# A change to a kernel

A Trainium2 kernel in Tile for eight cores. Each change is traced through the code before it is run; then its result is given, and at the end why.

## The inputs

From the reference program:

~~~python
kernel_name = 'mk_decoder_preln_d1_seqx_r4_75b89a'
~~~

The reference program's inputs, by name, type and shape, before any split over the cores:

~~~text
x: bfloat16 [4, 512, 512]
ctx_1024: bfloat16 [4, 512, 256]
L0_attn_Wq: bfloat16 [512, 2048]
L0_attn_Wk: bfloat16 [512, 128]
L0_attn_Wv: bfloat16 [512, 128]
L0_attn_Wo: bfloat16 [2048, 512]
L0_xattn_in_proj_w: bfloat16 [512, 256]
L0_xattn_conv_w: bfloat16 [512, 1, 4]
L0_xattn_conv_b: bfloat16 [512]
L0_xattn_x_proj_w: bfloat16 [48, 512]
L0_xattn_dt_proj_w: bfloat16 [512, 16]
L0_xattn_dt_proj_b: bfloat16 [512]
L0_xattn_A_log: bfloat16 [512, 16]
L0_xattn_D: bfloat16 [512]
L0_ffn_gate_w: bfloat16 [32, 512]
L0_ffn_gate_bias: bfloat16 [32]
L0_ffn_fc1_w: bfloat16 [256, 512]
L0_ffn_fc2_w: bfloat16 [512, 256]
L0_ffn_w1: bfloat16 [32, 256, 256]
L0_ffn_w2: bfloat16 [32, 256, 256]
L0_ffn_shared_up_w: bfloat16 [1024, 512]
L0_ffn_shared_down_w: bfloat16 [512, 1024]
~~~

## The kernel

This version passes the check below.

~~~python
from contextlib import ExitStack
import numpy as np
import ml_dtypes
import concourse.bass as bass
from concourse import mybir
from concourse.libnrt import get_dma_mask_from_physical, logical_to_physical_core_id
F32 = mybir.dt.float32
BF = mybir.dt.bfloat16
F16 = mybir.dt.float16
I32 = mybir.dt.int32
AF = mybir.ActivationFunctionType
ALU = mybir.AluOpType
PSUM = bass.MemoryType.PSUM
POOL = mybir.EngineType.Pool
PAIR = ("core_a", "core_b")
ALL = ("core_a", "core_b", "hbm")
SCALE = float(1.0 / np.sqrt(128.0))
def input_shard_spec():
    return {
        "x": (PAIR, None, None),
        "ctx_1024": (PAIR, None, None),
        "L0_ffn_w1": (ALL, None, None),
        "L0_ffn_w2": (ALL, None, None),
        "L0_ffn_shared_up_w": (ALL, None),
        "L0_ffn_shared_down_w": (None, ALL),
    }
def _route(arm, peer):
    src = arm.logical
    dst = src - src % 8 + peer
    ps = logical_to_physical_core_id(src)
    pd = logical_to_physical_core_id(dst)
    return pd % 8, arm.pa.rid, get_dma_mask_from_physical(ps, pd)
def _consts():
    eye = np.eye(128, dtype=np.float32)
    mk = np.zeros((2, 128, 2, 128), np.float32)
    mk[0, :, 0] = eye
    mk[1, :, 1] = eye
    ic = np.zeros((128, 160), np.float32)
    ic[:, 0:128] = eye
    for n in range(32):
        ic[16 + n, 128 + n] = 1
        ic[80 + n, 128 + n] = 1
    return mk, ic
def _sz(dt):
    return 4 if dt == F32 else 2
def kernel(tc, ins, outs):
    nc = tc.nc
    out = outs[0]
    x = ins["x"]
    ctx = ins["ctx_1024"]
    W = {k.split("_", 2)[2] if k.startswith("L0_") else k: v for k, v in ins.items()}
    bf = ml_dtypes.bfloat16
    mk_np, ic_np = _consts()
    hS = nc.sync.partition_id() % 2
    own = bass.ds(hS, 1)
    oth = bass.ds(1 - hS, 1)
    hV = nc.vector.partition_id() % 2
    ownV = bass.ds(hV, 1)
    with ExitStack() as st:
        P = st.enter_context(tc.tile_pool(name="P", bufs=1))
        PS = st.enter_context(tc.tile_pool(name="PS", bufs=1, space=PSUM))
        DR = st.enter_context(tc.tile_pool(name="DR", bufs=1, space=bass.MemoryType.DRAM))
        nm = [0]
        def T(shape, dt, name, off, bufs=1):
            return P.tile(shape, dt, name=name, tag=name, bufs=bufs, offset=off)
        class Region:
            def __init__(self, base, size):
                self.p, self.end = base, base + size
            def __call__(self, shape, dt, name, bufs=1):
                n = _sz(dt) * int(np.prod(shape[1:]))
                n = (n + 31) // 32 * 32
                off = self.p
                self.p += n * bufs
                assert self.p <= self.end, (name, self.p, self.end)
                if bufs > 1:
                    return lambda: T(shape, dt, name, off, bufs)
                return T(shape, dt, name, off)
        def ps(tag, bufs, shape=(128, 512), dt=F32):
            nm[0] += 1
            return PS.tile(list(shape), dt, name=f"{tag}{nm[0]}", tag=tag, bufs=bufs)
        K = 1024
        base = [0]
        def region(size):
            size = int(size)
            r = base[0]
            base[0] += size
            return r, size
        cst = region(106.75 * K)
        rW, rA, rE, rM, rD, rX = (region(k * K) for k in (16, 16, 27, 10, 24, 8))
        C = Region(*cst)
        every = C([128, 8, 5120], BF, "every")
        gpar = C([128, 2, 2, 128], F32, "gpar")
        xdr = C([112, 512], F32, "xdr")
        gath = nc.dram_tensor("gath", [2, 8, 128, 512], BF).ap()
        cc = st.enter_context(
            tc.collective(
                replica_groups=[list(range(8))],
                shared_outs=[every[:], gpar[:], xdr[:], gath],
                sems=6,
            )
        )
        s_w, s_x, s_g, s_o = cc.sems[0], cc.sems[1], cc.sems[2:4], cc.sems[4:6]
        def cnt(src, dst):
            return bin(get_dma_mask_from_physical(
                logical_to_physical_core_id(src), logical_to_physical_core_id(dst)
            )).count("1")
        def pair_send(dst, srcs, sem, lat):
            for arm in tc.SwitchCoreId([POOL], n=128):
                r = arm.logical % 8
                tp, rid, mask = _route(arm, r ^ 1)
                cc.remote_dma(
                    dst, srcs[r % 2], remote_sem=sem, pid=tp, routing_id=rid, dma_engine_mask=mask
                )
                cc.wait_inc(sem, cnt(arm.logical ^ 1, arm.logical), acquire=[dst], expected_ns=lat)
        A = Region(rD[0] + 4 * K, 28 * K)
        D = Region(*rD)
        xnT = D([128, 4, 512], F16, "xnT")
        inw = A([128, 2, 256], BF, "inw")
        ctx_sb = A([128, 4, 256], BF, "ctx_sb")
        idc = C([128, 160], BF, "idc")
        xs = C([128, 2, 2, 512], BF, "xs")
        cw = C([128, 2, 4], BF, "cw")
        cb = C([128, 2], BF, "cb")
        xpw = A([48, 2, 128], BF, "xpw")
        dtw = C([128, 2, 112], BF, "dtw")
        dtb = C([128, 2], BF, "dtb")
        dpar = C([128, 2], BF, "dpar")
        alog = C([128, 2, 16], BF, "alog")
        wk = A([128, 4, 128], BF, "wk")
        wv = A([128, 4, 128], BF, "wv")
        nc.vector.memset(dtw[:], 0.0)
        blocks = lambda k, pat: W[k].rearrange(pat, two=2, p=128)[own]
        nc.scalar.dma_start(out=ctx_sb[:], in_=ctx[0].rearrange("(b p) m -> p b m", p=128))
        nc.scalar.dma_start(out=idc[:], in_=nc.inline_tensor(ic_np.astype(bf), name="c_id")[:, :])
        nc.sync.dma_start(out=inw[:], in_=blocks("in_proj_w", "(j two p) d -> two p j d"))
        nc.sync.dma_start(out=cw[:], in_=blocks("conv_w", "(j two p) o t -> two p j (o t)"))
        xv = x[0].rearrange("(j two p) d -> p j two d", two=2, p=128)
        for j in range(2):
            nc.scalar.dma_start(out=xs[:, j], in_=xv[:, j])
        nc.sync.dma_start(out=xpw[:], in_=blocks("x_proj_w", "r (j two p) -> two r j p"))
        nc.sync.dma_start(out=alog[:], in_=blocks("A_log", "(j two p) n -> two p j n"))
        nc.sync.dma_start(out=cb[:], in_=blocks("conv_b", "(j two p) -> two p j"))
        nc.sync.dma_start(out=dtw[:, :, 0:16], in_=blocks("dt_proj_w", "(j two p) r -> two p j r"))
        nc.sync.dma_start(out=dtb[:], in_=blocks("dt_proj_b", "(j two p) -> two p j"))
        nc.sync.dma_start(out=dpar[:], in_=blocks("D", "(j two p) -> two p j"))
        nc.sync.dma_start(out=wk[:], in_=W["Wk"].rearrange("(k p) e -> p k e", p=128))
        nc.sync.dma_start(out=wv[:], in_=W["Wv"].rearrange("(k p) e -> p k e", p=128))
        w1n = T([128, 4, 2, 256], BF, "w1n", rA[0] + 8 * K)
        w2n = T([128, 4, 2, 256], BF, "w2n", rA[0] + 12 * K)
        upn = T([128, 4, 128], BF, "upn", rA[0] + 5 * K)
        dnn = T([128, 4, 128], BF, "dnn", rA[0] + 6 * K)
        xn = T([128, 4, 512], F16, "xn", rE[0] + 18 * K)
        gb = C([128, 32], BF, "gb")
        mk = C([128, 2, 128], F32, "mk")
        WQ = W["Wq"].rearrange("(k p) e -> p k e", p=128)
        def wload(name, slot, src):
            t = T([128, 4, 512], BF, name, slot)
            nc.sync.dma_start(out=t[:], in_=src)
            return t
        WO = W["Wo"].rearrange("(k p) e -> p k e", p=128)
        nc.sync.dma_start(out=w1n[:], in_=W["w1"].rearrange("e (a p) l -> p e a l", p=128))
        nc.sync.dma_start(out=w2n[:], in_=W["w2"].rearrange("e (a p) l -> p e a l", p=128))
        nc.sync.dma_start(out=upn[:], in_=W["shared_up_w"].rearrange("p (k d) -> p k d", k=4))
        nc.sync.dma_start(out=dnn[:], in_=W["shared_down_w"].rearrange("(k p) i -> p k i", p=128))
        wqs = [wload(f"wq{k}", rW[0] + 4 * K * k, WQ[:, :, 512 * k : 512 * (k + 1)]) for k in (0, 1)]
        nc.sync.dma_start(out=gb[:], in_=W["gate_bias"][:].unsqueeze(0).to_broadcast([128, 32]))
        nc.sync.dma_start(out=mk[:], in_=nc.inline_tensor(mk_np, name="c_mk")[own])
        fc1T = C([128, 4, 256], BF, "fc1T")
        fc2T = C([128, 2, 512], BF, "fc2T")
        gwT = C([128, 4, 32], BF, "gwT")
        xdp = T([112, 512], F32, "xdp", rW[0] + 8 * K)
        st.enter_context(tc.manual_schedule(engines={
            mybir.EngineType.PE, mybir.EngineType.Activation, mybir.EngineType.DVE, POOL,
            mybir.EngineType.SP,
        }))
        V = nc.vector
        warm = T([128, 512], BF, "warm", rE[0] + 25 * K)
        V.memset(warm[:], 0.0)
        idb = idc[:, 0:128]
        idh = C([128, 128], F16, "idh")
        idf = C([128, 128], F32, "idf")
        cbf = C([128, 2], F32, "cbf")
        cwf = C([128, 2, 4], F32, "cwf")
        mhalf = C([128, 1], F32, "mhalf")
        V.memset(mhalf[:], -0.5)
        ctxT = [A([128, 512], BF, f"ctxT{m}") for m in range(2)]
        inT = A([128, 2, 256], BF, "inT")
        u = C([128, 2, 512], F32, "u")
        xh = A([128, 2, 515], BF, "xh")
        xl = A([128, 2, 515], BF, "xl")
        uh = A([128, 2, 512], BF, "uh")
        ul = A([128, 2, 512], BF, "ul")
        xpT = A([128, 2, 112], BF, "xpT")
        xd32 = A([112, 512], F32, "xd32")
        diag = A([128, 8, 128], BF, "diag")
        va = C([128, 4, 129], F16, "va")
        nc.gpsimd.memset(xh[:, :, 0:3], 0.0)
        nc.gpsimd.memset(xl[:, :, 0:3], 0.0)
        nc.gpsimd.memset(xpT[:], 0.0)
        nc.gpsimd.memset(va[:, :, 128:129], 1.0)
        def pe_busy(n):
            t = ps("y", 1)
            for _ in range(n):
                nc.tensor.matmul(t[:], lhsT=warm[:, 0:128], rhs=warm[:], start=True, stop=True)
        pe_busy(8)
        for m in range(2):
            t = ps("m", 3, (128, 512), BF)
            for b in range(4):
                nc.tensor.transpose(
                    t[:, b * 128 : (b + 1) * 128], ctx_sb[:, b, m * 128 : (m + 1) * 128], idb
                )
            (V.tensor_copy if m else nc.scalar.copy)(ctxT[m][:], t[:])
        t = ps("m", 3, (128, 2, 256), BF)
        for m in range(2):
            for b in range(2):
                nc.tensor.transpose(
                    t[:, m, b * 128 : (b + 1) * 128], inw[:, b, m * 128 : (m + 1) * 128], idb
                )
        V.tensor_copy(inT[:], t[:])
        pe_busy(4)
        xin = []
        for e in range(2):
            p = ps("bc", 2)
            xin.append(p)
            for k in range(2):
                nc.tensor.matmul(
                    p[:], lhsT=inT[:, k, e * 128 : (e + 1) * 128], rhs=ctxT[k][:],
                    start=(k == 0), stop=(k == 1),
                )
        pe_busy(2)
        V.tensor_copy(cwf[:], cw[:])
        nc.scalar.copy(xh[:, 0, 3:515], xin[0][:])
        nc.scalar.copy(xh[:, 1, 3:515], xin[1][:])
        for k in range(4):
            V.tensor_scalar(diag[:, k, :], idb, cwf[:, 0, k : k + 1], None, ALU.mult)
        nc.gpsimd.tensor_tensor(
            diag[:, 4:8], idb.unsqueeze(1).to_broadcast([128, 4, 128]),
            cwf[:, 1].unsqueeze(2).to_broadcast([128, 4, 128]), ALU.mult,
        )
        nc.gpsimd.tensor_copy(idf[:], idb)
        for e in range(2):
            V.tensor_tensor(xl[:, e, 3:515], xin[e][:], xh[:, e, 3:515], ALU.subtract)
        aexp = C([128, 2, 16], F32, "aexp")
        nc.scalar.activation(aexp[:], alog[:], AF.Exp)
        V.tensor_copy(cbf[:], cb[:])
        tx = ps("m", 3, (128, 2, 64), BF)
        for e in range(2):
            nc.tensor.transpose(tx[:, e, 0:48], xpw[:, e, :], idb[0:48, 0:48])
        qs = [ps("S", 2), ps("S", 2)]
        for e in range(2):
            i = 0
            for s in (xh, xl):
                for k in range(4):
                    nc.tensor.matmul(
                        qs[e][:], lhsT=diag[:, e * 4 + k, :], rhs=s[:, e, k : k + 512],
                        start=(i == 0), stop=(i == 7),
                    )
                    i += 1
            nc.scalar.activation(u[:, e, :], qs[e][:], AF.Silu, bias=cbf[:, e : e + 1])
        V.tensor_copy(xpT[:, :, 0:48], tx[:, :, 0:48])
        V.tensor_copy(xpT[:, :, 64:112], tx[:, :, 0:48])
        V.tensor_copy(idh[:], idb)
        f_s6 = C([128, 6], F32, "s6", 4)
        f_mv = C([128, 2], F32, "mv", 4)
        f_rs = C([128, 1], F32, "rs", 4)
        def ln_stats(src):
            s6, mv, rs = f_s6(), f_mv(), f_rs()
            V.bn_stats(s6[:], src)
            V.bn_aggr(mv[:], s6[:])
            V.tensor_scalar(mv[:, 1:2], mv[:, 1:2], 1e-5, None, ALU.add)
            nc.gpsimd.tensor_tensor(rs[:], mv[:, 1:2], mhalf[:], ALU.pow)
            return mv, rs
        LX = [(f_s6(), f_mv(), f_rs()) for _ in range(4)]
        for b in range(2):
            V.bn_stats(LX[b][0][:], xs[:, 0, b, :])
        dtT = C([112, 2, 128], BF, "dtT")
        for e in range(2):
            V.tensor_copy(uh[:, e, :], u[:, e, :])
            V.tensor_tensor(ul[:, e, :], u[:, e, :], uh[:, e, :], ALU.subtract)
            if e == 0:
                V.bn_stats(LX[2][0][:], xs[:, 1, 0, :])
        p = ps("m", 3)
        for e in range(2):
            for k, s in enumerate((uh, ul)):
                nc.tensor.matmul(
                    p[0:112, :], lhsT=xpT[:, e, :], rhs=s[:, e, :],
                    start=(e == 0 and k == 0), stop=(e == 1 and k == 1),
                )
        nc.scalar.copy(xdp[:], p[0:112, :])
        for arm in tc.SwitchCoreId([POOL], n=128):
            r = arm.logical % 8
            tp, rid, mask = _route(arm, r ^ 1)
            cc.remote_dma(xdr[:], xdp[:], remote_sem=s_x, pid=tp, routing_id=rid, dma_engine_mask=mask)
        V.bn_stats(LX[3][0][:], xs[:, 1, 1, :])
        V.tensor_copy(dtw[:, :, 64:80], dtw[:, :, 0:16])
        for s6, mv, rs in LX:
            V.bn_aggr(mv[:], s6[:])
        for s6, mv, rs in LX:
            V.tensor_scalar(mv[:, 1:2], mv[:, 1:2], 1e-5, None, ALU.add)
            nc.gpsimd.tensor_tensor(rs[:], mv[:, 1:2], mhalf[:], ALU.pow)
        mine = T([128, 5120], BF, "mine", rM[0])
        def ex_t(e):
            t = ps("m", 3, (128, 1024), BF)
            if e < 4:
                for kl in range(2):
                    for a in range(2):
                        for h, w in ((0, w1n), (512, w2n)):
                            nc.tensor.transpose(
                                t[:, h + kl * 256 + a * 128 : h + kl * 256 + (a + 1) * 128],
                                w[:, e, a, kl * 128 : (kl + 1) * 128], idb,
                            )
            else:
                for k in range(4):
                    nc.tensor.transpose(t[:, k * 128 : (k + 1) * 128], upn[:, k, :], idb)
                    nc.tensor.transpose(t[:, 512 + k * 128 : 512 + (k + 1) * 128], dnn[:, k, :], idb)
            return lambda eng: eng(mine[:, e * 1024 : (e + 1) * 1024], t[:])
        for e in (0, 1):
            ex_t(e)(nc.scalar.copy)
        t = ps("m", 3, (128, 2, 128), BF)
        for j in range(2):
            nc.tensor.transpose(t[0:112, j, :], dtw[:, j, :], idb)
        pe_busy(9)
        for arm in tc.SwitchCoreId([POOL], n=128):
            cc.wait_inc(s_x, cnt(arm.logical ^ 1, arm.logical), acquire=[xdr[:]], expected_ns=5000)
        for b in range(4):
            _, mv, rs = LX[b]
            V.tensor_scalar(
                xn[:, b, :], xs[:, b // 2, b % 2, :], mv[:, 0:1], rs[:], ALU.subtract, ALU.mult
            )
        V.tensor_copy(dtT[:], t[0:112, :, :])
        aneg = C([128, 2, 16], F32, "aneg")
        V.tensor_scalar(aneg[:], aexp[:], -1.0, None, ALU.mult)
        dtbf = C([128, 2], F32, "dtbf")
        V.tensor_copy(dtbf[:], dtb[:])
        dpf = C([128, 2], F32, "dpf")
        V.tensor_copy(dpf[:], dpar[:])
        for b in range(4):
            t = ps("m", 3, (128, 4, 128), F16)
            for k in range(4):
                nc.tensor.transpose(t[:, k, :], xn[:, b, k * 128 : (k + 1) * 128], idh[:])
            (V.tensor_copy if b % 2 else nc.scalar.copy)(xnT[:, :, b * 128 : (b + 1) * 128], t[:])
        kT = C([128, 512], F16, "kT")
        pk = ps("m", 3)
        for k in range(4):
            nc.tensor.matmul(pk[:], lhsT=wk[:, k, :], rhs=xnT[:, k, :], start=(k == 0), stop=(k == 3))
        pe_busy(6)
        xd = C([112, 512], BF, "xd")
        dt = T([128, 2, 512], F32, "dt", rX[0])
        dtu = T([128, 2, 512], F32, "dtu", rX[0] + 4 * K)
        E2 = Region(*rE)
        f_da = E2([128, 2, 256], F32, "da", 4)
        f_ss = E2([128, 2, 256], F32, "ss", 7)
        f_bs = E2([128, 1, 256], F32, "bs", 3)
        f_yt = lambda: T([128, 2, 256], F32, "yt", rE[0] + 8 * K + 14 * K + 3 * K)
        carry = C([128, 16, 2], F32, "carry")
        U = [dict() for _ in range(32)]
        y = [None, None]
        def lsl(i):
            c = i // 16
            return slice(c * 256, (c + 1) * 256)
        def sc_bc(i):
            u_ = [(0, i), (1, i - 2)]
            u_ = [(k, m) for k, m in u_ if 0 <= m < 32]
            bc = ps("bc", 2, (128, 2, 256))
            for k, m in u_:
                col = 128 + 16 * k + m % 16
                nc.tensor.matmul(
                    bc[:, k, :], lhsT=idc[0:112, col : col + 1].to_broadcast([112, 128]),
                    rhs=xd[:, lsl(m)], start=True, stop=True,
                )
            if i < 32:
                bs = f_bs()
                nc.scalar.copy(bs[:, 0, :], bc[:, 0, :])
                U[i]["bs"] = bs
            if i >= 2:
                U[i - 2]["c"] = bc
        def sc_da(i):
            da = f_da()
            U[i]["da"] = da
            for j in range(2):
                nc.scalar.activation(
                    da[:, j, :], dt[:, j, lsl(i)], AF.Exp, scale=aneg[:, j, i % 16 : i % 16 + 1]
                )
        def sc_db(i):
            ss = f_ss()
            U[i]["s"] = ss
            nc.gpsimd.tensor_tensor(
                ss[:], dtu[:, :, lsl(i)], U[i]["bs"][:].to_broadcast([128, 2, 256]), ALU.mult
            )
        f_pT = D([128, 4, 512], F16, "pT", 2)
        f_qT = D([128, 2, 256], F16, "qT", 2)
        f_o16 = D([128, 2, 2, 128], F16, "o16", 2)
        rcs = C([128, 32], F32, "rcs")
        rbad = C([128, 32], BF, "rbad")
        rbig = C([128, 32], BF, "rbig")
        nbf = C([1, 1], F32, "nbf")
        nbad = C([1, 1], I32, "nbad")
        mx = C([128, 1], F32, "mx")
        oTt = D([128, 16, 256], F16, "oT")
        H = [dict() for _ in range(8)]
        def at_q(hp, a):
            d = H[hp]
            wq = wqs[hp // 2]
            if a == 0:
                d["qp"] = ps("m", 3)
            p = d["qp"]
            for k in range(4):
                c = (hp % 2) * 256 + a * 128
                nc.tensor.matmul(
                    p[:, a * 256 : (a + 1) * 256], lhsT=wq[:, k, c : c + 128],
                    rhs=xqT[:, k, :, :], start=(k == 0), stop=(k == 3),
                )
            if a == 1:
                d["q"] = f_qT()
                nc.scalar.copy(d["q"][:], p[:].rearrange("p (a q) -> p a q", a=2))
        def at_s(hp, t4):
            d = H[hp]
            if t4 == 0:
                d["p"] = f_pT()
            s = ps("S", 2)
            nc.tensor.matmul(
                s[:], lhsT=kT[:, t4 * 128 : (t4 + 1) * 128], rhs=d["q"][:], start=True, stop=True
            )
            nc.scalar.activation(d["p"][:, t4, :], s[:], AF.Exp, scale=SCALE)
        def at_av(hp):
            d = H[hp]
            d["av"] = []
            for qb in range(2):
                av = ps("m", 3, (128, 2, 129))
                for a in range(2):
                    for t4 in range(4):
                        c = a * 256 + qb * 128
                        nc.tensor.matmul(
                            av[:, a, :], lhsT=d["p"][:, t4, c : c + 128], rhs=va[:, t4, :],
                            start=(t4 == 0), stop=(t4 == 3),
                        )
                d["av"].append(av)
        def at_norm(hp):
            d = H[hp]
            d["o"] = f_o16()
            for qb in range(2):
                rc = rcs[:, 4 * hp + 2 * qb : 4 * hp + 2 * qb + 2].unsqueeze(2)
                av = d["av"][qb]
                nc.vector.reciprocal(rc, av[:, :, 128:129])
                nc.vector.tensor_tensor(
                    d["o"][:, qb, :, :], av[:, :, 0:128], rc.to_broadcast([128, 2, 128]), ALU.mult
                )
        def at_t(hp):
            d = H[hp]
            t = ps("m", 3, (128, 4, 128), F16)
            for a in range(2):
                for qb in range(2):
                    nc.tensor.transpose(t[:, a * 2 + qb, :], d["o"][:, qb, a, :], idh[:])
            nc.scalar.copy(
                oTt[:, 2 * hp : 2 * hp + 2, :].rearrange("p a q -> p (a q)"),
                t[:].rearrange("p a q -> p (a q)"),
            )
        def sc_scan(i, j):
            ss, da = U[i]["s"], U[i]["da"]
            nc.vector.tensor_tensor_scan(
                ss[:, j, :], da[:, j, :], ss[:, j, :],
                0.0 if i < 16 else carry[:, i % 16, j : j + 1], ALU.mult, ALU.add,
            )
        def sc_carry(i):
            if i < 16:
                nc.gpsimd.tensor_copy(carry[:, i, :], U[i]["s"][:, :, 255])
        def sc_mul(i):
            ss = U[i]["s"]
            nc.vector.tensor_tensor(
                ss[:], ss[:], U[i]["c"][:, 1:2, :].to_broadcast([128, 2, 256]), ALU.mult
            )
        def sc_add(i):
            if i % (4 if i < 16 else 2):
                nc.gpsimd.tensor_tensor(U[i]["s"][:], U[i - 1]["s"][:], U[i]["s"][:], ALU.add)
        def sc_sum(i):
            w = 4 if i < 16 else 2
            if i % w == w - 1:
                n = i % 16
                if n == w - 1:
                    y[i // 16] = ps("y", 1, (128, 2, 256))
                nc.tensor.matmul(
                    y[i // 16][:], lhsT=idf[:], rhs=U[i]["s"][:], start=(n == w - 1), stop=(n == 15)
                )
        def step(i, extras, small=()):
            def few(k):
                for op in small[k] if small else ():
                    op()
            if i + 2 < 34:
                sc_bc(i + 2)
            if i + 2 < 32:
                sc_da(i + 2)
            if 0 <= i - 1 < 32:
                sc_carry(i - 1)
            if i + 1 < 32:
                sc_db(i + 1)
            if i < 32:
                sc_scan(i, 0)
            few(0)
            if i < 32:
                sc_scan(i, 1)
            few(1)
            if 0 <= i - 2 < 32:
                sc_add(i - 2)
            if 0 <= i - 1 < 32:
                sc_mul(i - 1)
            few(2)
            for f in extras:
                f()
            if 0 <= i - 3 < 32:
                sc_sum(i - 3)
        V.tensor_tensor(xd32[:], xdp[:], xdr[:], ALU.add)
        V.tensor_copy(xd[:], xd32[:])
        V.tensor_tensor(xd[64:112, :], xd32[64:112, :], xd[64:112, :], ALU.subtract)
        pdt = []
        for j in range(2):
            p = ps("m", 3)
            pdt.append(p)
            nc.tensor.matmul(p[:], lhsT=dtT[:, j, :], rhs=xd[:], start=True, stop=True)
        xqT = C([128, 4, 2, 128], F16, "xqT")
        for j in range(2):
            V.tensor_copy(
                xqT[:, :, j : j + 1, :],
                xnT[:].rearrange("p k (j two q) -> p k j two q", j=2, two=2)[:, :, j, ownV, :],
            )
        V.tensor_copy(kT[:], pk[:])
        nc.scalar.activation(dt[:, 0, :], pdt[0][:], AF.Softplus, bias=dtbf[:, 0:1])
        V.tensor_tensor(dtu[:, 0, :], dt[:, 0, :], u[:, 0, :], ALU.mult)
        sc_bc(0)
        nc.scalar.activation(dt[:, 1, :], pdt[1][:], AF.Softplus, bias=dtbf[:, 1:2])
        V.tensor_tensor(dtu[:, 1, :], dt[:, 1, :], u[:, 1, :], ALU.mult)
        sc_da(0)
        sc_bc(1)
        sc_db(0)
        sc_da(1)
        at_q(0, 0)
        at_q(0, 1)
        p = ps("m", 3)
        for b in range(4):
            for k in range(4):
                nc.tensor.matmul(
                    p[:, b * 128 : (b + 1) * 128], lhsT=xnT[:, k, b * 128 : (b + 1) * 128],
                    rhs=wv[:, k, :], start=(k == 0), stop=(k == 3),
                )
        nc.scalar.copy(va[:, :, 0:128], p[:].rearrange("p (b e) -> p b e", b=4))
        at_q(1, 0)
        at_q(1, 1)
        for k in (2, 3):
            wqs.append(wload(f"wq{k}", rW[0] + 4 * K * k, WQ[:, :, 512 * k : 512 * (k + 1)]))
        fc1n = T([128, 2, 512], BF, "fc1n", rA[0])
        fc2n = T([128, 4, 256], BF, "fc2n", rA[0] + 2 * K)
        gwn = T([32, 512], BF, "gwn", rA[0] + 4 * K)
        nc.sync.dma_start(out=fc1n[:], in_=W["fc1_w"].rearrange("(a p) d -> p a d", p=128))
        nc.sync.dma_start(out=fc2n[:], in_=W["fc2_w"].rearrange("(a p) d -> p a d", p=128))
        nc.sync.dma_start(out=gwn[:], in_=W["gate_w"][:, :])
        wos = [None] * 4
        def wo_load(k):
            wos[k] = wload(f"wo{k}", (rW if k < 2 else rA)[0] + 4 * K * k, WO[:, 4 * k : 4 * k + 4, :])
        A2 = Region(*rA)
        x1 = A2([128, 2, 512], F32, "x1")
        z = A2([128, 2, 512], F32, "z")
        x2 = A2([128, 2, 512], F32, "x2")
        f_nb = C([128, 1], F32, "nb", 2)
        OP = [None, None]
        def oproj(qb, lo, hi):
            if lo == 0:
                OP[qb] = ps("m", 3)
            for k in range(lo, hi):
                nc.tensor.matmul(
                    OP[qb][:], lhsT=oTt[:, k, qb * 128 : (qb + 1) * 128], rhs=wos[k // 4][:, k % 4, :],
                    start=(k == 0), stop=(k == 15),
                )
        LS = [None, None]
        def x1_a(qb):
            nc.vector.tensor_tensor(
                x1[:, qb : qb + 1, :], OP[qb][:].unsqueeze(1), xs[:, qb, ownV, :], ALU.add
            )
        def at_flag():
            nc.vector.tensor_scalar(rbig[:], rcs[:], 1.0, None, ALU.is_gt)
            nc.vector.scalar_tensor_tensor(rbad[:], rcs[:], 2.0**-25, rbig[:], ALU.is_lt, ALU.max)
            p = ps("m", 3, (128, 32))
            nc.tensor.matmul(p[0:1, :], lhsT=va[:, 0, 128:129], rhs=rbad[:], start=True, stop=True)
            nc.vector.tensor_reduce(nbf[:], p[0:1, :], mybir.AxisListType.X, ALU.add)
            nc.vector.tensor_copy(nbad[:], nbf[:])
        def at_safe():
            for hp in range(8):
                d = H[hp]
                wq = T([128, 4, 256], BF, f"wqr{hp}", rD[0])
                nc.scalar.dma_start(out=wq[:], in_=WQ[:, :, 256 * hp : 256 * (hp + 1)])
                qp = ps("m", 3)
                for a in range(2):
                    for k in range(4):
                        nc.tensor.matmul(
                            qp[:, a * 256 : (a + 1) * 256], lhsT=wq[:, k, a * 128 : (a + 1) * 128],
                            rhs=xqT[:, k, :, :], start=(k == 0), stop=(k == 3),
                        )
                d["q"] = f_qT()
                nc.scalar.copy(d["q"][:], qp[:].rearrange("p (a q) -> p a q", a=2))
                d["p"] = f_pT()
                for a in range(2):
                    for qb in range(2):
                        s = ps("S", 2)
                        nc.tensor.matmul(
                            s[:], lhsT=d["q"][:, a, qb * 128 : (qb + 1) * 128], rhs=kT[:],
                            start=True, stop=True,
                        )
                        nc.vector.tensor_reduce(mx[:], s[:], mybir.AxisListType.X, ALU.max)
                        nc.vector.tensor_scalar(mx[:], mx[:], -SCALE, None, ALU.mult)
                        pe = T([128, 512], F16, f"pe{hp}{a}{qb}", rD[0] + 2 * K)
                        nc.scalar.activation(pe[:], s[:], AF.Exp, bias=mx[:], scale=SCALE)
                        t = ps("m", 3, (128, 4, 128), F16)
                        for t4 in range(4):
                            nc.tensor.transpose(t[:, t4, :], pe[:, t4 * 128 : (t4 + 1) * 128], idh[:])
                        c = a * 256 + qb * 128
                        nc.vector.tensor_copy(d["p"][:, :, c : c + 128], t[:])
                at_av(hp)
                at_norm(hp)
                at_t(hp)
            for qb in range(2):
                oproj(qb, 0, 16)
                x1_a(qb)
        def at_check():
            bad = nc.values_load(
                nbad[0:1, 0:1], engines=[mybir.EngineType.PE, mybir.EngineType.Activation, mybir.EngineType.DVE, mybir.EngineType.SP],
                min_val=0, max_val=4096,
            )
            with tc.If(bad > 0):
                at_safe()
        def x1_s(qb):
            LS[qb] = ln_stats(x1[:, qb, :])
        def x1_b(qb):
            mv, rs = LS[qb]
            nb = f_nb()
            nc.vector.tensor_scalar(nb[:], mv[:, 0:1], rs[:], -1.0, ALU.mult, ALU.mult)
            nc.scalar.activation(z[:, qb, :], x1[:, qb, :], AF.Silu, bias=nb[:], scale=rs[:])
        f_g = A2([128, 2, 2, 128], F32, "g", 2)
        YT = [None, None]
        def fin_a(c):
            L = slice(c * 256, (c + 1) * 256)
            YT[c] = yt = f_yt()
            for j in range(2):
                nc.vector.scalar_tensor_tensor(
                    yt[:, j, :], u[:, j, L], dpf[:, j : j + 1], y[c][:, j, :], ALU.mult, ALU.add
                )
        def fin_b(c):
            L = slice(c * 256, (c + 1) * 256)
            G[c] = g = f_g()
            yt = YT[c]
            for j in range(2):
                nc.vector.tensor_tensor(
                    g[:, :, j, :], yt[:, j, :].rearrange("p (r l) -> p r l", r=2),
                    z[:, j, L].rearrange("p (r l) -> p r l", r=2), ALU.mult,
                )
            pair_send(gpar[:, c], (g[:, 1], g[:, 0]), s_g[c], 4000)
        D2 = Region(*rD)
        f_nf = D2([128, 512], F32, "nf", 1)
        f_nh = D2([128, 512], BF, "nh", 1)
        f_nl = D2([128, 512], BF, "nl", 1)
        f_nxT = D2([128, 4, 128], BF, "nxT", 2)
        f_nlT = D2([128, 4, 128], BF, "nlT", 2)
        f_hs = D2([128, 8, 128], BF, "hs", 2)
        f_rl = D2([128, 2, 2, 128], BF, "rl", 5)
        f_rw = D2([128, 2, 2, 128], BF, "rw", 2)
        f_xl = D2([128, 2, 128], BF, "xlT", 2)
        f_yl = D2([128, 2, 128], BF, "ylT", 2)
        f_ob = D2([128, 512], BF, "ob", 2)
        f_cwT = D2([32, 128], BF, "cwT", 2)
        GS = {k: C([128, n], F32, "g_" + k) for k, n in
              (("ex", 32), ("sc", 32), ("sb", 32), ("m8", 32), ("gs", 8), ("g8", 8), ("pen", 4),
               ("t8", 8), ("ws", 32), ("sum", 1))}
        f_cwb = C([128, 32], BF, "cwb", 2)
        N = [dict(), dict()]
        def h_x2p(j, g):
            p = N[j]["xp"] = ps("m", 3)
            for c in range(4):
                jj, hh = c // 2, c % 2
                pc = p[:, c * 128 : (c + 1) * 128]
                nc.tensor.matmul(pc, lhsT=g[:, hh, jj, :], rhs=mk[:, hh, :], start=True, stop=False)
                nc.tensor.matmul(pc, lhsT=gpar[:, j, jj, :], rhs=mk[:, 1 - hh, :], start=False, stop=True)
        def h_x2v(j):
            nc.vector.tensor_tensor(x2[:, j, :], x1[:, j, :], N[j]["xp"][:], ALU.add)
            N[j]["ln"] = ln_stats(x2[:, j, :])
        def h_nf(j):
            mv, rs = N[j]["ln"]
            nf, nh = f_nf, f_nh
            nc.vector.tensor_scalar(nf[:], x2[:, j, :], mv[:, 0:1], rs[:], ALU.subtract, ALU.mult)
            nc.scalar.copy(nh[:], nf[:])
        def h_nl(j):
            nc.vector.tensor_tensor(f_nl[:], f_nf[:], f_nh[:], ALU.subtract)
        def h_t(j, which):
            s = (f_nh, f_nl)[which]
            d = (f_nxT, f_nlT)[which]()
            N[j]["nx" if which == 0 else "nl"] = d
            t = ps("m", 3, (128, 4, 128), BF)
            for k in range(4):
                nc.tensor.transpose(t[:, k, :], s[:, k * 128 : (k + 1) * 128], idb)
            nc.scalar.copy(d[:], t[:])
        def h_gate(j):
            lg = ps("m", 3, (128, 32))
            i = 0
            for s in (N[j]["nx"], N[j]["nl"]):
                for k in range(4):
                    nc.tensor.matmul(
                        lg[:], lhsT=s[:, k, :], rhs=gwT[:, k, :], start=(i == 0), stop=(i == 7)
                    )
                    i += 1
            ex = N[j]["ex"] = GS["ex"]
            nc.scalar.activation(ex[:], lg[:], AF.Exp, scale=-1.0)
        def h_route(j):
            ex = GS["ex"]
            sc, sb, m8, gs, g8, pen, t8, wsl_, sm = (GS[k] for k in
                ("sc", "sb", "m8", "gs", "g8", "pen", "t8", "ws", "sum"))
            cwb = N[j]["cwb"] = f_cwb()
            m83 = m8[:].rearrange("p (a b) -> p a b", a=4)
            sb3 = sb[:].rearrange("p (a b) -> p a b", a=4)
            V = nc.vector
            ops = [
                lambda: V.tensor_scalar(ex[:], ex[:], 1.0, None, ALU.add),
                lambda: V.reciprocal(sc[:], ex[:]),
                lambda: V.tensor_tensor(sb[:], sc[:], gb[:], ALU.add),
            ] + [
                lambda q=q: V.max(out=m8[:, 8 * q : 8 * q + 8], in_=sb[:, 8 * q : 8 * q + 8]) for q in range(4)
            ] + [
                lambda: V.memset(gs[:, 4:8], -1e30),
                lambda: V.tensor_tensor(gs[:, 0:4], m83[:, :, 0], m83[:, :, 1], ALU.add),
                lambda: V.max(out=g8[:], in_=gs[:]),
                lambda: V.tensor_scalar(pen[:], gs[:, 0:4], g8[:, 1:2], -1e30, ALU.is_lt, ALU.mult),
                lambda: V.tensor_tensor(sb3, sb3, pen[:].unsqueeze(2).to_broadcast([128, 4, 8]), ALU.add),
                lambda: V.max(out=t8[:], in_=sb[:]),
                lambda: V.scalar_tensor_tensor(wsl_[:], sb[:], t8[:, 7:8], sc[:], ALU.is_ge, ALU.mult),
                lambda: V.tensor_reduce(sm[:], wsl_[:], mybir.AxisListType.X, ALU.add),
                lambda: V.reciprocal(sm[:], sm[:]),
                lambda: V.tensor_scalar(cwb[:], wsl_[:], sm[:], 2.5, ALU.mult, ALU.mult),
            ]
            return ops
        def h_cw(j):
            cwb = N[j]["cwb"]
            t = ps("m", 3, (128, 128), BF)
            nc.tensor.transpose(t[0:32, :], cwb[:], idb)
            cwT = N[j]["cwT"] = f_cwT()
            nc.vector.tensor_copy(cwT[:], t[0:32, :])
            N[j]["cw"] = T([128, 32, 1, 128], BF, f"cwbc{j}", rE[0] if j else rM[0])
        def h_cwb(j, g):
            p = ps("bc", 2, (128, 4, 128)) if j else ps("m", 3, (128, 4, 128))
            for q in range(4):
                nc.tensor.matmul(
                    p[:, q, :], lhsT=idb[0:32, 4 * g + q : 4 * g + q + 1].to_broadcast([32, 128]),
                    rhs=N[j]["cwT"][:], start=True, stop=True,
                )
            nc.scalar.copy(N[j]["cw"][:, 4 * g : 4 * g + 4, 0, :], p[:])
        def l_lat(j):
            xlT = N[j]["xl"] = f_xl()
            nxT = N[j]["nx"]
            p = ps("m", 3, (128, 2, 128))
            for a in range(2):
                for k in range(4):
                    nc.tensor.matmul(
                        p[:, a, :], lhsT=fc1T[:, k, a * 128 : (a + 1) * 128], rhs=nxT[:, k, :],
                        start=(k == 0), stop=(k == 3),
                    )
            nc.scalar.copy(xlT[:], p[:])
        def l_up(j, i):
            nxT = N[j]["nx"]
            if i == 0:
                N[j]["hs"] = f_hs()
            p = ps("S", 2, (128, 4, 128))
            for a in range(4):
                for k in range(4):
                    nc.tensor.matmul(
                        p[:, a, :], lhsT=every[:, i + a, 4096 + k * 128 : 4096 + (k + 1) * 128],
                        rhs=nxT[:, k, :], start=(k == 0), stop=(k == 3),
                    )
            nc.scalar.activation(N[j]["hs"][:, i : i + 4, :], p[:], AF.Relu)
        def l_sq(j, i):
            r3 = N[j]["hs"][:, i : i + 4, :]
            nc.vector.tensor_tensor(r3, r3, r3, ALU.mult)
        def l_down(j):
            acc = N[j]["acc"] = ps("m", 3)
            for i in range(8):
                nc.tensor.matmul(
                    acc[:], lhsT=N[j]["hs"][:, i, :], rhs=every[:, i, 4608:5120], start=(i == 0), stop=False
                )
        def e_up(j, ep, sq):
            p = ps("S", 2, (128, 2, 2, 128))
            w = every[:, ep // 2]
            xlT = N[j]["xl"]
            for e2 in range(2):
                o = ((2 * ep + e2) % 4) * 1024
                for a in range(2):
                    for k in range(2):
                        nc.tensor.matmul(
                            p[:, e2, a, :], lhsT=w[:, o + k * 256 + a * 128 : o + k * 256 + (a + 1) * 128],
                            rhs=xlT[:, k, :], start=(k == 0), stop=(k == 1),
                        )
            rl = N[j][ep] = f_rl()
            nc.scalar.activation(rl[:], p[:], AF.Relu)
            if sq is not None:
                nc.scalar.activation(rl[:], rl[:], AF.Square)
        def e_mul(j, ep, sq):
            rl = N[j][ep]
            c = N[j]["cw"][:, 2 * ep : 2 * ep + 2].to_broadcast([128, 2, 2, 128])
            if sq is None:
                rw = f_rw()
                nc.vector.tensor_tensor(rw[:], rl[:], c, ALU.mult)
                nc.vector.tensor_tensor(rl[:], rw[:], rl[:], ALU.mult)
            else:
                nc.vector.tensor_tensor(rl[:], rl[:], c, ALU.mult)
        def e_down(j, ep):
            w = every[:, ep // 2]
            hT = N[j][ep]
            if ep == 0:
                N[j]["yl"] = ps("m", 3, (128, 2, 128))
            yl = N[j]["yl"]
            for e2 in range(2):
                o = ((2 * ep + e2) % 4) * 1024 + 512
                for b in range(2):
                    for a in range(2):
                        nc.tensor.matmul(
                            yl[:, b, :], lhsT=w[:, o + a * 256 + b * 128 : o + a * 256 + (b + 1) * 128],
                            rhs=hT[:, e2, a, :], start=(ep == 0 and e2 == 0 and a == 0 and b == 0),
                            stop=(ep == 15 and e2 == 1 and a == 1), skip_group_check=True,
                        )
        ov = out.rearrange("b (j two p) d -> j b two p d", two=2, p=128)
        def tail(j):
            acc, yl = N[j]["acc"], N[j]["yl"]
            ylT, ob = f_yl(), f_ob()
            nc.scalar.copy(ylT[:], yl[:])
            for b in range(2):
                nc.tensor.matmul(
                    acc[:], lhsT=ylT[:, b, :], rhs=fc2T[:, b, :], start=False, stop=(b == 1)
                )
            nc.vector.tensor_tensor(ob[:], acc[:], x2[:, j, :], ALU.add)
            for arm in tc.SwitchCoreId([POOL, mybir.EngineType.SP], n=128):
                r = arm.logical % 8
                if r == 0:
                    cc.wait_inc(s_o[j], sum(cnt(arm.logical + q, arm.logical) for q in range(1, 8)), acquire=[gath])
                    nc.sync.dma_start(out=ov[j, 0, 0], in_=ob[:])
                    for q in range(1, 8):
                        nc.sync.dma_start(out=ov[j, q // 2, q % 2], in_=gath[j, q])
                else:
                    tp, rid, mask = _route(arm, 0)
                    cc.remote_dma(
                        gath[j, r], ob[:], remote_sem=s_o[j], pid=tp, routing_id=rid, dma_engine_mask=mask
                    )
        def fc_t(which):
            if which == 0:
                t = ps("m", 3, (128, 4, 256), BF)
                for k in range(4):
                    for a in range(2):
                        nc.tensor.transpose(
                            t[:, k, a * 128 : (a + 1) * 128], fc1n[:, a, k * 128 : (k + 1) * 128], idb
                        )
                nc.vector.tensor_copy(fc1T[:], t[:])
            elif which == 1:
                t = ps("m", 3, (128, 2, 512), BF)
                for k in range(2):
                    for a in range(4):
                        nc.tensor.transpose(
                            t[:, k, a * 128 : (a + 1) * 128], fc2n[:, a, k * 128 : (k + 1) * 128], idb
                        )
                nc.vector.tensor_copy(fc2T[:], t[:])
            else:
                t = ps("m", 3, (128, 4, 32), BF)
                for k in range(4):
                    nc.tensor.transpose(t[:, k, :], gwn[:, k * 128 : (k + 1) * 128], idb[0:32, 0:32])
                nc.scalar.copy(gwT[:], t[:])
        inc = []
        def gather_weights():
            inc.append(cc.remote_dma_broadcast_einops(
                every[:], mine[:], remote_sem=s_w, repeat="R p f -> S p R f"
            ))
        G = [None, None]
        X = {i: [] for i in range(40)}
        FN = {i: [[], [], []] for i in range(40)}
        def fine(i, k, f, *a):
            FN[i][k].append(lambda: f(*a))
        def add(i, f, *a):
            X[i].append(lambda: f(*a))
        for i in range(14):
            hp = 1 + i // 2
            if i % 2 == 0:
                add(i, at_s, hp, 0)
                add(i, at_s, hp, 1)
                if hp >= 2:
                    add(i, at_t, hp - 2)
                if hp < 7:
                    if hp == 1:
                        add(i, at_q, hp + 1, 0)
                    add(i, at_q, hp + 1, 1)
            else:
                add(i, at_s, hp, 2)
                add(i, at_s, hp, 3)
                add(i, at_av, hp - 1)
                if hp < 6:
                    add(i, at_q, hp + 2, 0)
                add(i, at_norm, hp - 1)
        b = 14
        add(b, at_t, 6)
        add(b, at_av, 7)
        add(b, at_norm, 7)
        add(b + 1, oproj, 0, 0, 8)
        add(b + 1, at_t, 7)
        add(b + 1, at_flag)
        add(b + 2, oproj, 0, 8, 16)
        add(b + 3, oproj, 1, 0, 8)
        fine(b + 3, 1, x1_a, 0)
        add(b + 4, oproj, 1, 8, 16)
        fine(b + 5, 1, x1_a, 1)
        fine(b + 5, 2, at_check)
        add(b + 5, x1_s, 0)
        add(b + 5, x1_s, 1)
        add(b + 5, fin_a, 0)
        add(b + 6, x1_b, 0)
        add(b + 6, x1_b, 1)
        EX = {}
        for k in range(3):
            add(9 + 2 * k, fc_t, k)
            e = 2 + k
            add(1 + 2 * k, lambda e=e: EX.update({e: ex_t(e)}))
            fine(2 + 2 * k, 2, lambda e=e: EX[e](nc.vector.tensor_copy))
        add(7, gather_weights)
        add(2, wo_load, 0)
        for k in (1, 2, 3):
            add(7, wo_load, k)
        F = b + 7
        add(F, fin_b, 0)
        add(F + 2, lambda: h_x2p(0, G[0]))
        fine(F + 3, 0, h_x2v, 0)
        fine(F + 4, 0, h_nf, 0)
        fine(F + 4, 2, h_nl, 0)
        add(F + 4, h_t, 0, 0)
        add(F + 4, h_t, 0, 1)
        add(F + 5, lambda: cc.wait_inc(s_w, inc[0], acquire=[every[:]]))
        add(F + 5, h_gate, 0)
        add(F + 5, l_lat, 0)
        for k, op in enumerate(h_route(0)):
            fine(F + 6 + k // 9, k % 9 // 3, op)
        add(F + 6, l_up, 0, 0)
        add(F + 7, h_cw, 0)
        add(F + 7, l_up, 0, 4)
        fine(F + 8, 2, l_sq, 0, 0)
        fine(F + 8, 2, l_sq, 0, 4)
        add(F + 8, h_cwb, 0, 0)
        add(F + 8, h_cwb, 0, 1)
        add(F + 9, l_down, 0)
        ne = [0]
        LA = 3
        def moe(j, sq=None):
            ep = ne[0]
            if ep < 16:
                e_up(j, ep, sq)
            if ep % 2 == 0 and ep < 12:
                h_cwb(j, ep // 2 + 2)
            if 1 <= ep <= 16:
                e_mul(j, ep - 1, sq)
            if LA <= ep < 16 + LA:
                e_down(j, ep - LA)
            ne[0] += 1
        for i in range(F + 8, 35):
            add(i, moe, 0, 1)
        at_s(0, 0)
        at_s(0, 1)
        for f in (lambda: at_s(0, 3), lambda: at_s(0, 2)):
            X[0].insert(0, f)
        for i in range(35):
            step(i, X[i], FN[i])
        fin_a(1)
        fin_b(1)
        def M(n=1):
            for _ in range(n):
                if ne[0] < 16 + LA:
                    moe(0, 1)
                    if ne[0] == 16 + LA:
                        tail(0)
        def R(lo, hi):
            for op in RT[lo:hi]:
                op()
        M(5)
        h_x2p(1, G[1])
        h_x2v(1)
        h_nf(1)
        h_nl(1)
        M(3)
        h_t(1, 0)
        h_t(1, 1)
        M()
        RT = h_route(1)
        h_gate(1)
        l_lat(1)
        l_up(1, 0)
        R(0, 6)
        M()
        R(6, 12)
        l_up(1, 4)
        M()
        R(12, 18)
        M()
        h_cw(1)
        h_cwb(1, 0)
        h_cwb(1, 1)
        l_sq(1, 0)
        l_sq(1, 4)
        M(20)
        l_down(1)
        ne[0] = 0
        for ep in range(16 + LA):
            moe(1)
        tail(1)
~~~

## The check

Each version is built for the chip and then run in the instruction-level simulator with its race detector on. The run must end, and the outputs must be finite and agree with the reference within bounds. A version can fail by a data race, a semaphore race, a deadlock, NaN or inf, wrong values, a read of memory that it has not written, or a refusal by the build. The simulator fills memory that was never written with NaN and refuses most reads of bytes that still belong to an earlier tile. Tile gives a tile its slot at its first write; tiles of one tag take their slots in the order in which the code first writes them, while other ready work may be reordered; a deadlock over slots is found when the kernel is built.

## Change 1, to the kernel above

~~~diff
--- before.py
+++ after.py
@@ -669,13 +669,23 @@
                ("t8", 8), ("ws", 32), ("sum", 1))}
         f_cwb = C([128, 32], BF, "cwb", 2)
         N = [dict(), dict()]
-        def h_x2p(j, g):
-            p = N[j]["xp"] = ps("m", 3)
+        def h_x2p(j, g, part):
+            if part == 0:
+                N[j]["xp"] = ps("m", 3)
+            p = N[j]["xp"]
             for c in range(4):
                 jj, hh = c // 2, c % 2
                 pc = p[:, c * 128 : (c + 1) * 128]
-                nc.tensor.matmul(pc, lhsT=g[:, hh, jj, :], rhs=mk[:, hh, :], start=True, stop=False)
-                nc.tensor.matmul(pc, lhsT=gpar[:, j, jj, :], rhs=mk[:, 1 - hh, :], start=False, stop=True)
+                if part == 0:
+                    nc.tensor.matmul(
+                        pc, lhsT=g[:, hh, jj, :], rhs=mk[:, hh, :], start=(c == 0), stop=False,
+                        skip_group_check=True,
+                    )
+                else:
+                    nc.tensor.matmul(
+                        pc, lhsT=gpar[:, j, jj, :], rhs=mk[:, 1 - hh, :], start=False, stop=True,
+                        skip_group_check=True,
+                    )
         def h_x2v(j):
             nc.vector.tensor_tensor(x2[:, j, :], x1[:, j, :], N[j]["xp"][:], ALU.add)
             N[j]["ln"] = ln_stats(x2[:, j, :])
@@ -879,17 +889,17 @@
             hp = 1 + i // 2
             if i % 2 == 0:
                 add(i, at_s, hp, 0)
-                add(i, at_s, hp, 1)
                 if hp >= 2:
                     add(i, at_t, hp - 2)
                 if hp < 7:
                     if hp == 1:
                         add(i, at_q, hp + 1, 0)
                     add(i, at_q, hp + 1, 1)
+                add(i, at_s, hp, 1)
             else:
                 add(i, at_s, hp, 2)
+                add(i, at_av, hp - 1)
                 add(i, at_s, hp, 3)
-                add(i, at_av, hp - 1)
                 if hp < 6:
                     add(i, at_q, hp + 2, 0)
                 add(i, at_norm, hp - 1)
@@ -923,7 +933,8 @@
             add(7, wo_load, k)
         F = b + 7
         add(F, fin_b, 0)
-        add(F + 2, lambda: h_x2p(0, G[0]))
+        add(F + 1, lambda: h_x2p(0, G[0], 0))
+        add(F + 2, lambda: h_x2p(0, G[0], 1))
         fine(F + 3, 0, h_x2v, 0)
         fine(F + 4, 0, h_nf, 0)
         fine(F + 4, 2, h_nl, 0)
@@ -948,7 +959,11 @@
             ep = ne[0]
             if ep < 16:
                 e_up(j, ep, sq)
-            if ep % 2 == 0 and ep < 12:
+            if j == 1 and ep == 1:
+                h_cw(1)
+                for g in range(3):
+                    h_cwb(1, g)
+            if ep % 2 == 0 and (2 if j else 0) <= ep < 12:
                 h_cwb(j, ep // 2 + 2)
             if 1 <= ep <= 16:
                 e_mul(j, ep - 1, sq)
@@ -974,30 +989,29 @@
         def R(lo, hi):
             for op in RT[lo:hi]:
                 op()
+        RT = h_route(1)
+        h_x2p(1, G[1], 0)
         M(5)
-        h_x2p(1, G[1])
+        h_x2p(1, G[1], 1)
+        M()
         h_x2v(1)
+        M(2)
         h_nf(1)
         h_nl(1)
-        M(3)
+        M()
         h_t(1, 0)
         h_t(1, 1)
         M()
-        RT = h_route(1)
         h_gate(1)
         l_lat(1)
         l_up(1, 0)
         R(0, 6)
         M()
+        l_up(1, 4)
         R(6, 12)
-        l_up(1, 4)
+        l_sq(1, 0)
         M()
         R(12, 18)
-        M()
-        h_cw(1)
-        h_cwb(1, 0)
-        h_cwb(1, 1)
-        l_sq(1, 0)
         l_sq(1, 4)
         M(20)
         l_down(1)
~~~

### Trace

1. The hunks, in order.
   - `h_x2p(j, g, part)`: one PSUM bank of tag "m" is filled in two calls. Part 0 does the `g` matmuls with `start=(c == 0)`, and part 1 does the `gpar` matmuls with `start=False`.
   - Attention loop: `at_s(hp, 1)` moves behind `at_t` and `at_q`, and `at_av` moves ahead of `at_s(hp, 3)`. Tags "S" and "m", buffers pT and qT.
   - Steps F+1 and F+2 (22 and 23) call parts 0 and 1 for half 0.
   - `moe`: for j = 1, ep = 1 runs `h_cw(1)` and groups 0 to 2 of `h_cwb`. The periodic `h_cwb` starts at ep = 2 for j = 1 and at ep = 0 for j = 0.
   - Tail: `RT = h_route(1)` and part 0 for half 1 go ahead of `M(5)`, and part 1 goes after it. `h_x2v`, `h_nf`, `h_nl`, `l_up` and `l_sq` are spread between `M` calls, and the old `h_cw`/`h_cwb` calls leave.

2. Does the split accumulation add correctly? The tile is [128, 512] F32, one 2 KiB bank. At c = 0 `start=True` clears the has_written bits of the whole bank on all four quadrants and overwrites columns 0 to 127. At c = 1, 2, 3 the bits of columns 128 to 511 are clear, so `start=False` overwrites and sets them. Part 1 finds every bit set and adds. This is the Trainium skill's PSUM page on `first_mm`: a matmul without it overwrites where the bit is clear and adds where it is set. No other group opens in that bank while the tile lives. The arithmetic is right.

3. Half 0, steps 22 to 24. F = 14 + 7 = 21. `fin_b(0)` at step 21 sets `G[0] = g` before the lambda at step 22 evaluates it. Part 1 at step 23 reads `gpar[:, 0]`, which `cc.wait_inc(sem, ..., acquire=[dst])` in `pair_send` guards. `h_x2v` reads at step 24. The only "m" tile live then is this one, since both OP tiles end with `x1_a` at steps 17 and 19. It closes.

4. Attention reorder. At an even step `at_q(hp+1, 1)` writes a qT slot (2 bufs) before `at_s(hp, 1)` reads the q of hp. The slot taken is that of hp−1, whose last reader `at_s(hp-1, 3)` came one step earlier. At an odd step `at_av(hp-1)` reads the pT of hp−1, complete since the previous odd step, while `at_s(hp, 3)` writes the pT of hp. First writes of "m" keep their relative order, because `at_s` uses "S" only. Nothing is lost.

5. `moe` for j = 1. At ep = 1, `h_cw(1)` writes cwT and names the cw tile, then groups 0, 1, 2 cover experts 0 to 11, all before `e_mul(1, 0)` in the same call. At ep = 2, 4, …, 10 the groups are 3 to 7, so all eight are written. `cwb` comes from `R(12, 18)`, earlier in the code. "m" holds acc(1) and the `h_cw` transpose at that point, and yl(1) joins at ep = 3. Sound.

6. `RT = h_route(1)` early only takes the second `f_cwb` handle and builds lambdas, with no instruction traced. Its `ex` is `GS["ex"]`, written by `h_gate(1)` before `R(0, 6)`. Closed.

7. "m" slots in the tail: how many tiles does the code hold at `h_x2p(1, G[1], 0)`? The tag has 3.
   - `l_down(0)` at step F+9 = 30 takes `acc`. Its last user is `tail(0)`.
   - `for i in range(F + 8, 35): add(i, moe, 0, 1)` gives steps 29 to 34, six calls, ep 0 to 5. `e_down(0, 0)` runs when ep = 3 and takes `yl`, whose reader is also in `tail(0)`.
   - Part 0 for half 1 then takes the third slot as `N[1]["xp"]`. It is released only after `h_x2v(1)`, its sole reader.

8. What does `M(5)` allocate between part 0 and part 1? It runs ep = 6, 7, 8, 9, 10. At ep = 6 the test `ep % 2 == 0 and (2 if j else 0) <= ep < 12` with j = 0 is 0 <= 6 < 12, true, so `h_cwb(0, 5)` runs. Its line is `p = ps("bc", 2, (128, 4, 128)) if j else ps("m", 3, (128, 4, 128))`, so j = 0 asks for "m". That is a fourth live tile on three slots. ep = 8 and ep = 10 ask again for groups 6 and 7.

9. Can any of the three be freed first?
   - `acc` and `yl` end in `tail(0)`, which `M` calls only when `ne[0] == 19`. It needs `e_down` up to ep 15, and those need `cw` groups 5 to 7, which `h_cwb` itself makes.
   - `xp` ends in `h_x2v(1)`, which needs part 1's matmuls. Part 1 is traced after all of `M(5)`, and PE is among the engines of `tc.manual_schedule`, so its queue keeps the code's order: the matmuls of `h_cwb(0, 5)` stand in front of part 1.
   - So `h_cwb(0, 5)` waits for a slot freed by `h_x2v(1)`, `h_x2v(1)` waits for part 1, and part 1 waits on PE behind `h_cwb(0, 5)`. The cycle is closed.

10. Was this cycle in the version before? There `M(5)` ran ep 6 to 10 with only `acc` and `yl` held, so each `h_cwb` had the third slot in turn, and `h_x2p(1)` took it after the last "m" request of the j = 0 stream (ep 10). The three slots sufficed exactly, and the move of part 0 ahead of `M(5)` spends that one spare.

11. Remaining tail places. The M counts are 5, 1, 2, 1, 1, 1, 1, then up to 20, from ne = 6, so ne = 18 before `M(20)`, and `tail(0)` comes inside it. `l_sq(1, 0)` follows `l_up(1, 0)`, and `l_sq(1, 4)` follows `l_up(1, 4)`. No separate fault.

12. Weighing. The split accumulation and the attention reorder hold. The slot cycle of steps 7 to 9 does not depend on timing or data, and arises wherever PE keeps the written order. The forecast is a deadlock over the "m" slots, met when the kernel is built, before any value is computed. The only doubt is whether the builder would let part 1 pass in front of `h_cwb`.

Verdict before the run: it deadlocks (chance of passing: 5 in 100).

### Result

The version deadlocked.

~~~text
concourse.bass_interp.DeadlockException: Deadlock detected!
Tile m256_3319 (needed by I-3320, InstMatmult from kernel.py::755) is waiting for a slot of tag 'm' of pool 'PS' (bufs=3); all of that tag's slots are held by m244_2916, m250_2978, m254_3302.
If the tiles on a line above must be live at the same time, raise bufs= for their tag or give some of them another tag.
Core 0, ins I-3321, InstMatmult from kernel.py::755 deadlocked waiting for instruction I-3320, InstMatmult from kernel.py::755 to start in instruction I-3321
Core 0, ins I-3322, InstMatmult from kernel.py::755 deadlocked waiting for instruction I-3320, InstMatmult from kernel.py::755 to start in instruction I-3322
Core 0, ins I-3324, InstTensorCopy from kernel.py::759 deadlocked waiting for instruction I-3322, InstMatmult from kernel.py::755 to complete in instruction I-3324
Core 0, ins I-3324, InstTensorCopy from kernel.py::759 deadlocked waiting for instruction I-3321, InstMatmult from kernel.py::755 to complete in instruction I-3324
Core 0, ins I-3324, InstTensorCopy from kernel.py::759 deadlocked waiting for instruction I-3320, InstMatmult 
~~~

## Trying a fix

Steps 7 to 9 found it: `m256_3319` is the bank of `h_cwb(0, 5)`, and `m244_2916`, `m250_2978`, `m254_3302` are `acc`, `yl`, `xp`. Groups 5 to 7 need slots outside "m"; after the scan, tag "bc" is idle, so the early part 0 can stay.

~~~diff
--- before.py
+++ after.py
@@ -751,5 +751,5 @@
             N[j]["cw"] = T([128, 32, 1, 128], BF, f"cwbc{j}", rE[0] if j else rM[0])
         def h_cwb(j, g):
-            p = ps("bc", 2, (128, 4, 128)) if j else ps("m", 3, (128, 4, 128))
+            p = ps("bc", 2, (128, 4, 128)) if j or g > 4 else ps("m", 3, (128, 4, 128))
             for q in range(4):
                 nc.tensor.matmul(
~~~

Groups 5, 6 and 7 run at ep 6, 8 and 10, all after `step(34)`, when the last `sc_mul` has read its "bc" bank. Each tile is freed by its own scalar copy, so two slots suffice. "m" then holds `acc`, `yl` and `xp` until `h_x2v(1)`, with no fourth request. PSUM keeps its eight banks. The remaining risk is a fault later in the reordered tail that the deadlock hid; the traced orders there show none. Chance of passing: 90 in 100.

The patched version passed the check.

The run confirms that the build no longer stops and that the reordered tail passes the race and value checks; the patched version was not run on a chip. The patch cures the fault for the check and keeps the early part 0. Groups 5 to 7 now share two "bc" slots. The try's "need slots outside "m"" is too strong: giving `xp` a "bc" slot, or moving part 0 behind `M(5)`, would also leave these groups a slot of "m". The second is untested.

## Why change 1 failed

The rule that decides the case is that three slots cannot hold four tiles that must be live at once. It is in the code's `bufs` of 3 and in the message. Before the change, `h_x2p(1)` ran whole after `M(5)`, past half 0's last `h_cwb` request for an "m" slot, at ep 10.

On a chip. The build stops while the instructions are being ordered, so no program exists and nothing reaches a chip.

The trace in hindsight. The trace's forecast was right, by the true cause. Steps 7 to 9 decided it.

Step 4 has two slips, neither touching the verdict. "whose last reader `at_s(hp-1, 3)` came one step earlier" is false at hp = 1: the `X[0].insert` lines put `at_s(0, 3)` in step 0 itself, ahead of `at_q(2, 1)`. Likewise "complete since the previous odd step" is false at step 1, where the pT of hp 0 was completed in step 0.

Step 9 inferred PE's fixed order from `tc.manual_schedule`; the result settles step 12's doubt whether part 1 could pass in front of `h_cwb`. The patched version's pass agrees with steps 2 to 6 and 11, which found no other fault.

To carry over. When an accumulation into a PSUM tile is split into two calls under a fixed engine order, compare with `bufs` the most tiles of its tag that must be live at once between the calls: the split tile, those still held, and each tile requested there until its last use. Tiles requested there one after another can share one slot.
